# A change to a kernel

A Trainium2 kernel in raw Bass. Each change is traced through the code before it is run; then its result is given, and at the end why.

## The inputs

From the reference program:

~~~python
kernel_name = 'mk_conv_attn_hybrid_d2_conv_nchw256_r4_ddac19'
~~~

The reference program's inputs, by name, type and shape:

~~~text
x: float32 [4, 64, 56, 56]
L0_conv_w1c: float32 [32, 64]
L0_conv_b1c: float32 [32]
L0_conv_w2c: float32 [32, 64]
L0_conv_b2c: float32 [32]
L0_conv_w3c: float32 [64, 64]
L0_conv_b3c: float32 [64]
L0_conv_bn1_g: float32 [32]
L0_conv_bn1_b: float32 [32]
L0_conv_bn1_m: float32 [32]
L0_conv_bn1_v: float32 [32]
L0_conv_cw1: float32 [32, 32]
L0_conv_bn2_g: float32 [32]
L0_conv_bn2_b: float32 [32]
L0_conv_bn2_m: float32 [32]
L0_conv_bn2_v: float32 [32]
L0_conv_cw2: float32 [8, 32]
L0_conv_cw2_b: float32 [8]
L1_attn_att_w: float32 [192]
L1_attn_z_w: float32 [64, 128]
L1_attn_z_b: float32 [64]
L1_attn_r_w: float32 [64, 128]
L1_attn_r_b: float32 [64]
L1_attn_f_w: float32 [64, 128]
L1_attn_f_b: float32 [64]
L1_ffn_Wg: float32 [64, 8]
L1_ffn_bg: float32 [8]
L1_ffn_W1: float32 [8, 64, 256]
L1_ffn_b1: float32 [8, 256]
L1_ffn_W2: float32 [8, 256, 64]
L1_ffn_b2: float32 [8, 64]
~~~

## The kernel

This version passes the check below. Parts that the changes do not touch are left out, as marked.

~~~python
from contextlib import ExitStack
import numpy as np
import concourse.bass as bass
from concourse import mybir
F32 = mybir.dt.float32
F16 = mybir.dt.float16
ALU = mybir.AluOpType
ACT = mybir.ActivationFunctionType
AX = mybir.AxisListType
B, C, H, W = 4, 64, 56, 56
PIX = H * W
PAIRS = B // 2
# ... lines 13 to 15 left out
NH, SP = 8, 8
NQ = 4
ROWS = 8
CH = ROWS * W
NCH = H // ROWS
# ... lines 21 to 30 left out
    at, out = 0, {}
# ... lines 32 to 42 left out
def conv_prepare(nc, x, consts, tok_c, cst, tok, x1, x2p, x3st, x3_dram, x3_sent):
    with ExitStack() as ctx:
        def sb(name, shape, dt=F32):
            return ctx.enter_context(nc.sbuf_tensor(name, shape, dt))
        def sem(name):
            return ctx.enter_context(nc.semaphore(name))
# ... lines 49 to 54 left out
        var = sb("cp_var", [128, PAIRS])
# ... lines 56 to 60 left out
        psx = ctx.enter_context(nc.psum_tensor("cp_psx", [128, 2, 4, BANK], F32))
# ... lines 62 to 80 left out
        def mat(name, i=0, n=128):
            a = CONV_COLS[name][0] + i * n
            return cst[:, a:a + n]
# ... lines 84 to 106 left out
                def link(ins):
                    n[0] += 1
                    ins.then_inc(dve, 1)
                    v.wait_ge(dve, n[0])
# ... lines 111 to 200 left out
def conv_main(nc, x, cst, front, win, x3_dram, x3_sent, conv_out, tres_in, last_in, early_added):
    with ExitStack() as ctx:
# ... lines 203 to 206 left out
        def sem(name):
            return ctx.enter_context(nc.semaphore(name))
        QCH = CH // NQ
        EXT = QCH // 2
        ND, RING = 3, 18
        diff = sb("cm_diff", [128, ND, NQ, CH])
        hid = sb("cm_hid", [128, 2, B, CH])
        lg = sb("cm_lg", [128, RING, CH])
# ... lines 215 to 254 left out
        def mat(name, n=128):
            a = CONV_COLS[name][0]
            return cst[:, a:a + n]
# ... lines 258 to 521 left out
TT = 128
NT = -(-PIX // TT)
LAST = PIX - (NT - 1) * TT
GROUP = 4
NG = -(-NT // GROUP)
E, HID = 8, 256
HT = E * HID // 128
EP = E // 2
# ... lines 530 to 536 left out
TVEC = {n: i for i, n in enumerate(["keep", "one", "wa", "wb", "wc", "bz", "br", "bf"])}
# ... lines 538 to 541 left out
def columns_of(k):
    return slice(k * CH, (k + 1) * CH) if isinstance(k, int) else bass.ds(k * CH, CH)
def tile_tokens(n):
    return TT if n < NT - 1 else LAST
def group_tiles(g):
    return range(GROUP * g, min(NT, GROUP * (g + 1)))
def attention(nc, tok, tres, xa, xhat, xT, xs, vh, vl, wa, attn, early_added, last_in, t1_dram, in_t, rden_dram):
    with ExitStack() as ctx:
# ... lines 550 to 553 left out
        def sem(name):
            return ctx.enter_context(nc.semaphore(name))
# ... lines 556 to 561 left out
        DP, DN = 16, CH // 16
# ... lines 563 to 571 left out
        halves = sb("at_halves", [DP, 2, DN])
        den = sb("at_den", [DP, DN])
        var = sb("at_var", [128, PAIRS, 2 * NT])
# ... lines 575 to 577 left out
        sq = flat[:, 0:NT * 128].rearrange("p (n c) -> p n c", c=128)
        hi = [attn[:, B - PAIRS + t, :].bitcast(F16)[:, 0:PIX] for t in range(PAIRS)]
        lo = [attn[:, B - PAIRS + t, :].bitcast(F16)[:, PIX:2 * PIX] for t in range(PAIRS)]
# ... lines 581 to 593 left out
        var_done = sem("at_var_done")
# ... lines 595 to 598 left out
        back_out = sem("at_back_out")
        hi_done = sem("at_hi_done")
        ready = sem("at_ready")
        chain = sem("at_chain")
        split = sem("at_split")
# ... lines 604 to 617 left out
        exp_done = sem("at_exp_done")
        sum_done = sem("at_sum_done")
# ... lines 620 to 626 left out
        def mat(name, i=0, n=128):
            a = TOK_COLS[name][0] + i * n
            return tok[:, a:a + n]
# ... lines 630 to 646 left out
        def before(b, q, n):
# ... lines 648 to 650 left out
        def back_bank(t, g):
            if t == 0:
                return ps_a if g % 2 else ps_m[:, RB - 1, :]
            return ps_s[:, 1, g % 2, :]
        def sum_rows(m):
            return slice(64, 128) if m % 2 == 0 else slice(0, 64)
        def group_rows(g):
            return tile_tokens(group_tiles(g)[-1])
# ... lines 659 to 663 left out
        with nc.Block() as block:
            @block.sync
            def _(sp):
# ... lines 667 to 670 left out
                def stack(t):
                    sp.wait_ge(stored[t], 16)
                    sp.wait_ge(split, NG + t)
                    for i in range(2):
                        part = slice(64 * i, 64 * i + 64)
                        sp.dma_start(xs[0:64, 2 * t + i, :], hi[t][part, :]).then_inc(spread[2 * t + i], 16)
                        sp.dma_start(xs[64:128, 2 * t + i, :], lo[t][part, :]).then_inc(spread[2 * t + i], 16)
# ... lines 678 to 734 left out
            def _(pe):
# ... lines 736 to 811 left out
                def body(b, q, i, par):
# ... lines 813 to 858 left out
            def _(act):
# ... lines 860 to 863 left out
                def body(b, q, i, par):
# ... lines 865 to 890 left out
                def turn_out(t, g):
                    tiles = group_tiles(g)
                    w = group_rows(g)
                    here = slice(tiles[0], tiles[-1] + 1)
# ... lines 895 to 901 left out
                def turn_back_out(t, g):
                    at = group_columns(g)
                    bank = back_bank(t, g)[:, 0:at.stop - at.start]
                    act.wait_ge(back, t * NG + g + 1)
                    act.copy(xhat[:, t, at], bank).then_inc(back_out, 1)
                    if t == 0:
                        act.activation(hi[t][:, at], bank, ACT.Identity, bias=vec("one"),
                                       scale=vec("keep")).then_inc(hi_done, 1)
                def first_half(t):
                    act.wait_ge(back_out, (t + 1) * NG)
                    act.activation(hi[t], xhat[:, t, :], ACT.Identity, bias=vec("one"),
                                   scale=vec("keep")).then_inc(hi_done, 1)
# ... lines 914 to 923 left out
            def _(v):
                n = [0]
                def link(ins):
                    n[0] += 1
                    ins.then_inc(chain, 1)
                    v.wait_ge(chain, n[0])
# ... lines 930 to 936 left out
                def by_row(tile, g):
                    tiles = group_tiles(g)
                    return tile[0:group_rows(g), tiles[0]:tiles[-1] + 1, :].rearrange("p n (i c) -> p (n i) c", i=2)
                def add(t):
# ... lines 941 to 949 left out
                def normalize(t, g):
                    at = by_row(xT[:, t, :, :], g)
                    v.wait_ge(rstd_done, t * NG + g + 1)
                    v.tensor_tensor(at, at, rstd[0:group_rows(g), t, rows(g)].unsqueeze(2).broadcast_to(list(at.shape)),
                                    ALU.mult).then_inc(normed, 1)
                def lower(g):
                    at = group_columns(g)
                    v.wait_ge(hi_done, g + 1)
                    v.scalar_tensor_tensor(out=lo[0][:, at], in0=back_bank(0, g)[:, 0:at.stop - at.start],
                                           scalar=vec("keep"), in1=hi[0][:, at], op0=ALU.mult,
                                           op1=ALU.subtract).then_inc(split, 1)
                def second_half(t):
                    v.wait_ge(hi_done, NG + t)
                    v.scalar_tensor_tensor(out=lo[t], in0=xhat[:, t, :], scalar=vec("keep"), in1=hi[t],
                                           op0=ALU.mult, op1=ALU.subtract).then_inc(split, 1)
# ... lines 965 to 974 left out
                for i in range(2):
                    part = slice(64 * i, 64 * i + 64)
# ... lines 977 to 980 left out
                for i in range(2):
                    part = slice(64 * i, 64 * i + 64)
                    v.tensor_copy(proj[part, i, 63:64], vec("wa")[part])
# ... lines 984 to 998 left out
                def block_out(n, par):
                    v.wait_ge(sum_done, n * SL + SL)
                    v.wait_ge(divided, n + 1)
                    v.tensor_copy(stage[:, par, :], ps_a[:, 0:CH]).then_inc(sums_out, 1)
                def invert(n):
                    v.wait_ge(gathered, (n + 1) * 32)
                    v.tensor_tensor(den[:, :], halves[:, 0, :], halves[:, 1, :], ALU.add).then_inc(den_summed, 1)
                    v.wait_ge(den_summed, n + 1)
                    v.reciprocal(den[:, :], den[:, :]).then_inc(inverted, 1)
                def body(b, q, i, par):
                    step = (b, q) if isinstance(q, int) else None
                    for e in range(RO):
                        if b < B:
                            v.wait_ge(rough_done, i * RO + e + 1)
                            v.tensor_reduce(mpart[:, e // NCH, e % NCH:e % NCH + 1], ps_m[0:NORM, e % RB, 0:CH],
                                            AX.X, ALU.max).then_inc(rough_max, 1)
# ... lines 1015 to 1027 left out
                    if b < B:
                        v.wait_ge(rough_max, i * RO + RO)
                        v.tensor_reduce(mtop[:, :], mpart[:, :, :], AX.X, ALU.max).then_inc(top_done, 1)
# ... lines 1031 to 1040 left out
def gates_and_experts(nc, tok, ffn_c, wa, xhat, xT, attn, tres, in_t, t1_dram, out):
    with ExitStack() as ctx:
        def sb(name, shape, dt=F32):
            return ctx.enter_context(nc.sbuf_tensor(name, shape, dt))
        def sem(name):
            return ctx.enter_context(nc.semaphore(name))
        R = NT * 2
        NHB = 8
# ... lines 1049 to 1056 stand in the diff
        wt = sb("wt", [128, PAIRS, PIX], F16)
        hb = sb("ge_hb", [128, 2])
        var = sb("ge_var", [128, R])
        rstd = sb("ge_rstd", [128, R])
        mhalf = sb("ge_mhalf", [128, R])
        lg = sb("ge_lg", [128, R, E])
        eq = sb("ge_eq", [128, R, E])
        one1 = sb("ge_one1", [128, R, E])
        best = sb("ge_best", [128, 4, R])
        hid = sb("ge_hid", [128, NHB, CH])
        wide = sb("ge_wide", [128, CH])
        part = sb("ge_part", [128, EP, CH])
# ... lines 1069 to 1083 stand in the diff
            return hidden_banks(b, k)[j % len(hidden_banks(b, k))]
        def back_bank(t, g):
            return ps[:, 4] if t == 0 else ps_n[:, 0]
# ... lines 1087 to 1091 left out
        tanh_done = sem("ge_tanh_done")
        used = sem("ge_used")
        dve = sem("ge_dve")
        wt_zero = sem("ge_wt_zero")
# ... lines 1096 to 1099 left out
        var_done = sem("ge_var_done")
        rstd_done = sem("ge_rstd_done")
        normed = sem("ge_normed")
        back = sem("ge_back")
        back_out = sem("ge_back_out")
        hi_done = sem("ge_hi_done")
        split = sem("ge_split")
# ... lines 1107 to 1113 stand in the diff
        w_out = sem("ge_w_out")
        h_done = sem("ge_h_done")
# ... lines 1116 to 1119 left out
        part_done = sem("ge_part_done")
        sum_done = sem("ge_sum_done")
        total_done = sem("ge_total_done")
        res_done = sem("ge_res_done")
        sent = sem("ge_sent")
        def mat(name, i=0, n=128):
            cols, tile = (FFN_COLS, ffn) if name in FFN_COLS else (TOK_COLS, tok)
            a = cols[name][0] + i * n
            return tile[:, a:a + n]
        def vec(name):
            a = TOK_COLS["tvec"][0] + TVEC[name]
            return tok[:, a:a + 1]
        def group_rows(g):
# ... lines 1133 to 1147 stand in the diff
                        k = pair * 2 + i
                        body(b, k, b * NCH + k, (b, pair * 2 + i - 1))
        with nc.Block() as block:
            @block.sync
# ... lines 1152 to 1164 stand in the diff
                                 tres[64 * i:64 * i + 64, b // 2, columns_of(k)]).then_inc(sent, 16)
                units(sp, body)
                sp.wait_ge(sent, 16 * UNITS)
            @block.tensor
# ... lines 1169 to 1179 stand in the diff
                def gate_sums(n):
                    (t, k), j = divmod(n // 3, NCH), n % 3
                    pe.wait_ge(input_done, n + 1)
# ... lines 1183 to 1189 stand in the diff
                def turn(t, g):
                    at, n = tokens_of(g)
                    pe.wait_ge(used, t * NCH + min(NCH, -(-(at + n) // CH)))
# ... lines 1193 to 1199 stand in the diff
                                        tres[:, t, n * TT:n * TT + w], mat("centre"), start=True, stop=True)
# ... lines 1201 to 1207 stand in the diff
                        ins = pe.transpose(back_bank(t, g)[:, (n % GROUP) * TT:(n % GROUP) * TT + w],
                                           xT[0:w, t, n, :], mat("ident")[0:w, 0:w])
                    ins.then_inc(back, 1)
                def logits(t, g):
                    pe.wait_ge(back_out, t * NG + g + 1)
# ... lines 1213 to 1219 left out
                def turn_weights(t, g):
                    pe.wait_ge(w_done, t + 1)
                    if g >= 2:
                        pe.wait_ge(w_out, t * NG + g - 1)
                    for n in group_tiles(g):
                        w = tile_tokens(n)
                        ins = pe.transpose(ps_n[0:16, g % 2, n % GROUP * TT:n % GROUP * TT + w],
# ... lines 1227 to 1258 stand in the diff
                    ep = j // HP2
                    n, a, h = order(ep)[j % HP2]
                    if j % HP2 == 0 and (before or ep >= 2):
                        pe.wait_ge(part_done, u * EP + ep - 1)
                    pe.wait_ge(gelu_done, u * HT + j + 1)
                    ins = pe.matmul(ps_o[64 * a:64 * a + 64, ep % 2, 0:CH], mat("w2", n, C), hid[:, j % NHB, :],
                                    start=(h == 0), stop=(h == 1), tile_position=(0, 64 * a))
# ... lines 1266 to 1271 stand in the diff
                    pe.matmul(ps_w[:, 0:CH], spread16[:, s * 128:(s + 1) * 128], wt[:, b // 2, columns_of(k)],
                              start=True, stop=True).then_inc(wide_done, 1)
                def body(b, k, u, before):
# ... lines 1275 to 1281 stand in the diff
                        for h, w in enumerate((w1h, w1l)):
# ... lines 1283 to 1292 stand in the diff
                        for j in group:
                            hidden(j)
# ... lines 1295 to 1298 left out
                        for j in group:
                            if j >= HP2:
                                outer(j - HP2, u, before)
                            elif before:
                                outer(HT - HP2 + j, u - 1, True)
                        if HP2 + 2 in group and before:
# ... lines 1305 to 1311 stand in the diff
                    pe.matmul(ps_t[64 * i:64 * i + 64, 0:CH], mat("fold", 0, C), total[:, 1, :], start=True,
# ... lines 1313 to 1319 stand in the diff
                    outer(j, UNITS - 1, True)
                fold(B - 1, UNITS - 1)
            @block.scalar
            def _(act):
# ... lines 1324 to 1332 stand in the diff
                    tiles = group_tiles(g)
                    w = group_rows(g)
                    here = slice(tiles[0], tiles[-1] + 1)
# ... lines 1336 to 1387 stand in the diff
                    for j in range(HT):
                        n = order(j // HP2)[j % HP2][0]
                        act.wait_ge(h_done, u * HT + j + 1)
                        if before or j >= NHB:
                            act.wait_ge(o_done, u * EP + j // HP2 - 1)
# ... lines 1393 to 1400 stand in the diff
                n_dve = [0]
                def link(ins):
                    n_dve[0] += 1
                    ins.then_inc(dve, 1)
                    v.wait_ge(dve, n_dve[0])
# ... lines 1406 to 1412 stand in the diff
                    link(v.scalar_tensor_tensor(out=f, in0=f, scalar=1.0, in1=z, op0=ALU.add, op1=ALU.mult))
                    link(v.tensor_tensor(r, r, f, ALU.add))
                    v.scalar_tensor_tensor(out=tres[:, t, at], in0=r, scalar=0.5, in1=tres[:, t, at],
                                           op0=ALU.mult, op1=ALU.add).then_inc(used, 1)
                def by_row(tile, g):
                    tiles = group_tiles(g)
                    return tile[0:group_rows(g), tiles[0]:tiles[-1] + 1, :].rearrange("p n (i c) -> p (n i) c", i=2)
# ... lines 1420 to 1426 stand in the diff
                    at = by_row(xT[:, t, :, :], g)
# ... lines 1428 to 1436 stand in the diff
                        p = TT if a == 0 else LAST
                        bg = mat("bg", 0, 2 * E)[0:p].unsqueeze(1).broadcast_to([p, w - a, 2 * E])
                        ins = v.tensor_tensor(lg[0:p, 2 * a:2 * w, :].rearrange("p (n i) e -> p n (i e)", i=2),
                                              logit_bank(t)[0:p, 16 * a:16 * w].rearrange("p (n c) -> p n c", c=16),
                                              bg, ALU.add)
# ... lines 1442 to 1466 stand in the diff
                def weights_out(t, g):
                    at, n = tokens_of(g)
                    v.wait_ge(w_half, t * NG + g + 1)
                    v.tensor_tensor(wt[32:48, t, at:at + n], ps_n[0:16, g % 2, 0:n], wt[0:16, t, at:at + n],
                                    ALU.subtract).then_inc(w_out, 1)
# ... lines 1472 to 1517 stand in the diff
                        if before or ep >= 1:
                            v.wait_ge(part_done, u * EP + ep)
                        v.tensor_copy(wide[:, :], ps_w[:, 0:CH]).then_inc(wide_out, 1)
                        v.wait_ge(o_done, u * EP + ep + 1)
                        v.wait_ge(wide_out, u * EP + ep + 1)
                        if ep == 1 and before:
                            residual(*before, u - 1)
                        if before:
                            v.wait_ge(sum_done, u * 3)
# ... lines 1527 to 1534 stand in the diff
                    v.wait_ge(total_done, u + 1)
                    v.tensor_tensor(at, at, ps_t[64 * i:64 * i + 64, 0:CH], ALU.add).then_inc(res_done, 1)
# ... lines 1537 to 1539 left out
            def _(pool):
                def root(t, g):
                    w = group_rows(g)
# ... lines 1543 to 1578 stand in the diff
    tok = np.zeros((128, TOK_N), f)
# ... lines 1580 to 1582 left out
        at = cols[name][0] + i * a.shape[1]
# ... lines 1584 to 1621 left out
    v[:, TVEC["wa"]] = np.tile(a[:C], 2)
# ... lines 1623 to 1628 left out
def build(nc, x, conv_c, tok_c, ffn_c, out):
# ... lines 1630 to 1633 left out
    with ExitStack() as whole:
# ... lines 1635 to 1641 left out
        wa = sb("wa", [128, 3 * C])
# ... lines 1643 to 1655 left out
        xhat = second_window(win)
        with nc.sbuf_tensor("attn", [128, B, PIX], F32) as attn:
# ... lines 1658 to 1666 left out
        at = CONV_COLS[name][0] + i * a.shape[1]
# ... lines 1668 to 1723 left out
~~~

## The check

Each version is built for the chip and then run in the instruction-level simulator with its race detector on. The run must end, and the outputs must be finite and agree with the reference within bounds. A version can fail by a data race, a semaphore race, a deadlock, NaN or inf, wrong values, a read of memory that it has not written, or a refusal by the build. The simulator fills memory that was never written with NaN and refuses most reads of bytes that still belong to an earlier tile.

## Change 1, to the kernel above

~~~diff
--- before.py
+++ after.py
@@ -1049,8 +1049,11 @@
         NB = PAIRS * NCH
         UNITS = B * NCH
         HP2 = HT // EP
-        WIDE_AT = 5
-        TURN_D, BACK_D = 2, 5
+        HALF = 4 * GROUP * TT
+        EARLY, SECOND_AT, WIDE_AT = 2, 6, 12
+        PLAIN = NCH + EARLY
+        TURN_D, BACK_D = 3, 6
+        FRONT = NG + BACK_D + 1
         ffn = sb("ffn", [128, FFN_N])
         w1h = sb("w1h", [128, E * HID], F16)
         w1l = sb("w1l", [128, E * HID], F16)
@@ -1069,15 +1072,27 @@
         total = sb("ge_total", [128, 2, CH])
         spread16 = sb("ge_spread16", [128, 2 * EP * 128], F16)
         ps = ctx.enter_context(nc.psum_tensor("ge_ps", [128, 8, BANK], F32))
-        g3 = hid[:, 0:6, :].rearrange("p (g j) n -> p g j n", j=3)
         own = [attn[:, 2 * t:2 * t + 2, :].rearrange("p b n -> p (b n)") for t in range(PAIRS)]
-        sq = [own[t][:, 0:NT * 128].rearrange("p (n c) -> p n c", c=128) for t in range(PAIRS)]
+        spent = own[0][:, PIX:PIX + 6 * CH].rearrange("p (j n) -> p j n", n=CH)
+        sq = [own[t][:, 0:(NT - 1) * 128].rearrange("p (n c) -> p n c", c=128) for t in range(PAIRS)]
         own16 = [own[t].bitcast(F16).rearrange("p (b n) -> p b n", b=4) for t in range(PAIRS)]
         hi = [own16[t][:, 2, :] for t in range(PAIRS)]
         lo = [own16[t][:, 3, :] for t in range(PAIRS)]
         ps_o, ps_w, ps_t, ps_n = ps[:, 2:4], ps[:, 4], ps[:, 5], ps[:, 6:8]
         def narrow(b, k):
-            return b == 0 and k < WIDE_AT
+            return b < 2 and b * NCH + k < WIDE_AT
+        def gate_tile(t, k, j):
+            if t == 0:
+                return hid[:, 3 * (k % 2) + j, :]
+            if k == 0:
+                return part[:, j, :]
+            if k == 1:
+                return total[:, j - 1, :] if j else part[:, EP - 1, :]
+            return spent[:, 3 * (k % 2) + j, :]
+        def gate_bank(n):
+            return ps[:, n % 4] if n < 3 * PLAIN else ps_n[:, n % 2]
+        def cut(p):
+            return slice(0, HALF) if p == 0 else slice(HALF, PIX)
         def hidden_banks(b, k):
             return (0, 1) if narrow(b, k) else (0, 1, 6, 7)
         def hidden_bank(b, k, j):
@@ -1107,7 +1122,7 @@
         stacked = [sem(f"ge_stacked{t}") for t in range(PAIRS)]
         logits_done = sem("ge_logits_done")
         diff_done = sem("ge_diff_done")
-        exp_done = sem("ge_exp_done")
+        share_done = sem("ge_share_done")
         w_done = sem("ge_w_done")
         w_turned = sem("ge_w_turned")
         w_half = sem("ge_w_half")
@@ -1133,15 +1148,18 @@
             return tile_tokens(group_tiles(g)[-1])
         def rows_of(g):
             return slice(2 * GROUP * g, min(R, 2 * GROUP * (g + 1)))
+        def squares(t, g):
+            at = group_tiles(g)[0] if g < NG - 1 else 0
+            return sq[t][0:group_rows(g), at:at + len(group_tiles(g)), :]
         def tokens_of(g):
             tiles = group_tiles(g)
             return tiles[0] * TT, sum(tile_tokens(n) for n in tiles)
         def order(ep):
             return [((2 * ep + a) * 2 + h, a, h) for h in range(2) for a in range(2)]
         def units(eng, body):
-            for k in range(NCH):
-                body(0, k, k, (0, k - 1) if k else None)
-            for b in range(1, B):
+            for u in range(2 * NCH):
+                body(*divmod(u, NCH), u, divmod(u - 1, NCH) if u else None)
+            for b in range(2, B):
                 body(b, 0, b * NCH, (b - 1, NCH - 1))
                 with eng.Fori(0, NCH // 2) as pair:
                     for i in (1, 2):
@@ -1152,13 +1170,19 @@
             def _(sp):
                 sp.dma_start(ffn[:, :], ffn_c).then_inc(ffn_in, 16)
                 sp.dma_start(tres[:, 1, :], t1_dram[1]).then_inc(in_t[1], 16)
-                for t in range(PAIRS):
-                    sp.wait_ge(split, t + 1)
+                def stack(t, p):
+                    sp.wait_ge(split, t * NG + (4 if p == 0 else NG))
+                    at = cut(p)
                     for i in range(2):
                         part_i = slice(64 * i, 64 * i + 64)
-                        sp.dma_start(own16[t][0:64, i, :], hi[t][part_i, :]).then_inc(stacked[t], 16)
-                        sp.dma_start(own16[t][64:128, i, :], lo[t][part_i, :]).then_inc(stacked[t], 16)
+                        sp.dma_start(own16[t][0:64, i, at], hi[t][part_i, at]).then_inc(stacked[t], 16)
+                        sp.dma_start(own16[t][64:128, i, at], lo[t][part_i, at]).then_inc(stacked[t], 16)
+                for p in range(2):
+                    stack(0, p)
                 def body(b, k, u, before):
+                    if (b, k) == (1, NCH - 1):
+                        for p in range(2):
+                            stack(1, p)
                     sp.wait_ge(res_done, u + 1)
                     i = b % 2
                     sp.dma_start(bass.AP(tensor=out.tensor, offset=b * C * PIX + k * CH, ap=[[PIX, C], [1, CH]]),
@@ -1169,11 +1193,15 @@
             def _(pe):
                 def gate_input(n):
                     (t, k), j = divmod(n // 3, NCH), n % 3
-                    if n >= 4:
+                    if n >= 3 * PLAIN + 2:
+                        pe.wait_ge(tanh_done, n - 1)
+                    elif n == 3 * PLAIN:
+                        pe.wait_ge(w_out, NG)
+                    elif n >= 4 and n < 3 * PLAIN:
                         pe.wait_ge(tanh_done, n - 3)
                     for i in range(2):
                         part = slice(64 * i, 64 * i + 64)
-                        ins = pe.matmul(ps[part, n % 4, 0:CH], mat("wx", 2 * j + i, C)[part, :],
+                        ins = pe.matmul(gate_bank(n)[part, 0:CH], mat("wx", 2 * j + i, C)[part, :],
                                         xhat[part, t, columns_of(k)], start=True, stop=False,
                                         tile_position=(64 * i, 64 * i))
                     ins.then_inc(input_done, 1)
@@ -1183,7 +1211,7 @@
                     for i in range(2):
                         part = slice(64 * i, 64 * i + 64)
                         other = slice(64 - 64 * i, 128 - 64 * i)
-                        ins = pe.matmul(ps[part, n % 4, 0:CH], wa[other, j * C:(j + 1) * C],
+                        ins = pe.matmul(gate_bank(n)[part, 0:CH], wa[other, j * C:(j + 1) * C],
                                         attn[other, 2 * t + 1, columns_of(k)], start=False, stop=True,
                                         tile_position=(64 - 64 * i, 64 * i))
                     ins.then_inc(gate_done, 1)
@@ -1193,7 +1221,7 @@
                     if g >= 2:
                         pe.wait_ge(turned_out, t * NG + g - 1)
                     elif t > 0:
-                        pe.wait_ge(w_out, t * NG)
+                        pe.wait_ge(tanh_done, 3 * NB)
                     for n in group_tiles(g):
                         w = tile_tokens(n)
                         ins = pe.matmul(ps_n[0:w, g % 2, (n % GROUP) * 128:(n % GROUP) * 128 + 128],
@@ -1201,7 +1229,9 @@
                     ins.then_inc(turned, 1)
                 def turn_back(t, g):
                     pe.wait_ge(normed, t * NG + g + 1)
-                    if g >= 1:
+                    if g >= 1 and t == 0:
+                        pe.wait_ge(split, g)
+                    elif g >= 1:
                         pe.wait_ge(back_out, t * NG + g)
                     for n in group_tiles(g):
                         w = tile_tokens(n)
@@ -1227,32 +1257,41 @@
                                            lg[0:w, 2 * n:2 * n + 2, :].rearrange("p r e -> p (r e)"),
                                            mat("ident")[0:w, 0:w])
                     ins.then_inc(w_turned, 1)
-                for i in range(NB):
-                    for n in range(3 * i, 3 * i + 3):
-                        gate_input(n)
-                        if n >= 1:
-                            gate_sums(n - 1)
-                    if i == NB - 1:
-                        gate_sums(3 * NB - 1)
+                for i in range(FRONT):
+                    if i < PLAIN:
+                        for n in range(3 * i, 3 * i + 3):
+                            gate_input(n)
+                            if n > 3 * i:
+                                gate_sums(n - 1)
+                        gate_sums(3 * i + 2)
                     if 0 <= i - TURN_D < NG:
                         turn(0, i - TURN_D)
                     if 0 <= i - BACK_D < NG:
                         turn_back(0, i - BACK_D)
                     if i == BACK_D + 1:
                         pe.wait_ge(ffn_in, 16)
-                    if 0 <= i - BACK_D - 1 < NG:
+                    if i > BACK_D:
                         logits(0, i - BACK_D - 1)
-                for g in range(NG):
-                    turn_weights(0, g)
-                def aside(k, j):
-                    if k == 0 and j % 2 == 0 and j // 2 < NG:
+                def aside(u, j):
+                    for at, groups in (((0, 0), (0, 1)), ((0, 2), (2, 3)), ((0, 6), (4, 5)), ((0, 10), (6,))):
+                        if (u, j) == at:
+                            for g in groups:
+                                turn_weights(0, g)
+                    if 1 <= u <= NCH - EARLY and j in (0, 4, 8, 12):
+                        n = 3 * (PLAIN + u - 1) + j // 4
+                        if j < 12:
+                            gate_input(n)
+                        if j > 0:
+                            gate_sums(n - 1)
+                    if u == SECOND_AT and j % 2 == 0 and j // 2 < NG:
                         turn(1, j // 2)
-                    if k == 2 and j % 2 == 0 and j // 2 < NG:
+                    if u == SECOND_AT + 2 and j % 2 == 0 and j // 2 < NG:
                         turn_back(1, j // 2)
-                    if k == 2 and j % 2 == 1 and j >= 3:
+                    if u == SECOND_AT + 2 and j % 2 == 1 and j >= 3:
                         logits(1, (j - 3) // 2)
-                    for at, groups in (((3, 14), (0, 1)), ((4, 2), (2, 3)), ((4, 6), (4, 5)), ((4, 10), (6,))):
-                        if (k, j) == at:
+                    for at, groups in (((SECOND_AT + 4, 6), (0, 1)), ((SECOND_AT + 4, 10), (2, 3)),
+                                       ((SECOND_AT + 4, 14), (4, 5)), ((SECOND_AT + 5, 2), (6,))):
+                        if (u, j) == at:
                             for g in groups:
                                 turn_weights(1, g)
                 def outer(j, u, before):
@@ -1266,6 +1305,8 @@
                     if j % HP2 == HP2 - 1:
                         ins.then_inc(o_done, 1)
                 def weights(b, k, u, ep):
+                    if b == 0 and ep == 0:
+                        pe.wait_ge(w_out, min(NG, (columns_of(k).stop - 1) // (GROUP * TT) + 1))
                     if ep >= 1 or not (isinstance(u, int) and u == 0):
                         pe.wait_ge(wide_out, u * EP + ep)
                     s = (b % 2) * EP + ep
@@ -1275,7 +1316,7 @@
                     def hidden(j):
                         n = order(j // HP2)[j % HP2][0]
                         behind = len(hidden_banks(b, k))
-                        if b == 0 and k == WIDE_AT and j < 4:
+                        if isinstance(u, int) and u == WIDE_AT and j < 4:
                             behind = 2
                         if before or j >= behind:
                             pe.wait_ge(gelu_done, u * HT + j - behind + 1)
@@ -1283,10 +1324,12 @@
                             ins = pe.matmul(ps[:, hidden_bank(b, k, j), 0:CH], w[:, n * 128:(n + 1) * 128],
                                             own16[b // 2][:, b % 2, columns_of(k)], start=(h == 0), stop=(h == 1))
                         ins.then_inc(h_done, 1)
-                    if b % 2 == 0 and isinstance(k, int) and k == 0:
-                        pe.wait_ge(stacked[b // 2], 64)
-                    if b == 0 and k in (0, WIDE_AT):
-                        pe.wait_ge(w_out, NG if k == 0 else 2 * NG)
+                    if b == 0 and k in (0, 4):
+                        pe.wait_ge(stacked[0], 64 if k == 0 else 128)
+                    if b == 2 and isinstance(k, int):
+                        pe.wait_ge(stacked[1], 128)
+                    if isinstance(u, int) and u == WIDE_AT:
+                        pe.wait_ge(w_out, 2 * NG)
                     size = 2 if narrow(b, k) else HP2
                     for first in range(0, HT, size):
                         group = range(first, first + size)
@@ -1305,7 +1348,7 @@
                             fold(before[0], u - 1)
                         if narrow(b, k):
                             for j in group:
-                                aside(k, j)
+                                aside(u, j)
                 def fold(b, u):
                     i = b % 2
                     pe.wait_ge(sum_done, u * 3 + 3)
@@ -1313,7 +1356,7 @@
                               stop=True, tile_position=(0, 64 * i)).then_inc(total_done, 1)
                 pe.wait_ge(cast, 2)
                 pe.wait_ge(w1l_done, 1)
-                pe.wait_ge(tanh_done, 3 * NB)
+                pe.wait_ge(tanh_done, 3 * PLAIN)
                 units(pe, body)
                 weights(B - 1, NCH - 1, UNITS - 1, EP - 1)
                 for j in range(HT - HP2, HT):
@@ -1324,9 +1367,11 @@
                 def tanh(t, k, j):
                     g = t * NCH + k
                     act.wait_ge(gate_done, 3 * g + j + 1)
-                    if j == 0 and g >= 2:
+                    if j == 0 and (2 <= g < NCH or k >= EARLY + 2):
                         act.wait_ge(used, g - 1)
-                    act.activation(g3[:, g % 2, j, :], ps[:, (3 * g + j) % 4, 0:CH], ACT.Tanh,
+                    elif j == 0 and t == 1 and k == EARLY:
+                        act.wait_ge(stacked[0], 128)
+                    act.activation(gate_tile(t, k, j), gate_bank(3 * g + j)[:, 0:CH], ACT.Tanh,
                                    bias=vec("bz") if j == 0 else hb[:, j - 1:j],
                                    scale=1.0 if j == 0 else 0.5).then_inc(tanh_done, 1)
                 def turn_out(t, g):
@@ -1336,52 +1381,55 @@
                     bank = ps_n[0:w, g % 2, 0:128 * len(tiles)]
                     act.wait_ge(turned, t * NG + g + 1)
                     act.copy(xT[0:w, t, here, :].rearrange("p n c -> p (n c)"), bank)
-                    act.activation(sq[t][0:w, here, :].rearrange("p n c -> p (n c)"), bank,
+                    if g == NG - 1:
+                        act.wait_ge(var_done, t * NG + 1)
+                    act.activation(squares(t, g).rearrange("p n c -> p (n c)"), bank,
                                    ACT.Square).then_inc(turned_out, 1)
                 def turn_back_out(t, g):
                     at, n = tokens_of(g)
                     act.wait_ge(back, t * NG + g + 1)
                     act.copy(xhat[:, t, at:at + n], back_bank(t, g)[:, 0:n]).then_inc(back_out, 1)
-                def first_half(t):
-                    act.wait_ge(back_out, (t + 1) * NG)
-                    act.copy(hi[t], xhat[:, t, :]).then_inc(hi_done, 1)
-                def weight_exp(t):
+                    if t == 0:
+                        act.copy(hi[t][:, at:at + n], back_bank(t, g)[:, 0:n]).then_inc(hi_done, 1)
+                def share(t):
                     act.wait_ge(diff_done, t + 1)
-                    act.activation(best[:, 2, :], best[:, 1, :], ACT.Exp).then_inc(exp_done, 1)
+                    act.activation(best[:, 2, :], best[:, 1, :], ACT.Tanh, scale=0.5).then_inc(share_done, 1)
                 def weights_half(t, g):
                     at, n = tokens_of(g)
                     act.wait_ge(w_turned, t * NG + g + 1)
                     act.copy(wt[0:16, t, at:at + n], ps_n[0:16, g % 2, 0:n]).then_inc(w_half, 1)
                 act.wait_ge(dve, 1)
-                for i in range(NB):
-                    for j in range(3):
-                        tanh(*divmod(i, NCH), j)
+                for i in range(FRONT):
+                    if i < PLAIN:
+                        for j in range(3):
+                            tanh(*divmod(i, NCH), j)
                     if 0 <= i - TURN_D < NG:
                         turn_out(0, i - TURN_D)
                     if 0 <= i - BACK_D < NG:
                         turn_back_out(0, i - BACK_D)
-                    if i == 3:
+                    if i == 4:
                         act.wait_ge(ffn_in, 16)
                         act.copy(w1h[:, :], mat("w1", 0, E * HID)).then_inc(cast, 1)
-                    if i == 4:
+                    if i == 5:
                         act.copy(spread16[:, :], mat("spread", 0, 2 * EP * 128)).then_inc(cast, 1)
-                    if i == BACK_D + NG:
-                        first_half(0)
-                weight_exp(0)
+                share(0)
                 act.wait_ge(wt_zero, 2)
-                for g in range(NG):
-                    weights_half(0, g)
-                def aside(k, j):
-                    if k == 0 and j % 2 == 1 and j // 2 < NG:
+                def aside(u, j):
+                    for at, groups in (((0, 1), (0, 1)), ((0, 3), (2, 3)), ((0, 7), (4, 5)), ((0, 11), (6,))):
+                        if (u, j) == at:
+                            for g in groups:
+                                weights_half(0, g)
+                    if 1 <= u <= NCH - EARLY and j in (5, 9, 13):
+                        tanh(1, EARLY + u - 1, (j - 5) // 4)
+                    if u == SECOND_AT and j % 2 == 1 and j // 2 < NG:
                         turn_out(1, j // 2)
-                    if k == 2 and j % 2 == 1 and j // 2 < NG:
+                    if u == SECOND_AT + 2 and j % 2 == 1 and j // 2 < NG:
                         turn_back_out(1, j // 2)
-                    if (k, j) == (3, 1):
-                        first_half(1)
-                    if (k, j) == (3, 11):
-                        weight_exp(1)
-                    for at, groups in (((3, 15), (0, 1)), ((4, 3), (2, 3)), ((4, 7), (4, 5)), ((4, 11), (6,))):
-                        if (k, j) == at:
+                    if (u, j) == (SECOND_AT + 4, 5):
+                        share(1)
+                    for at, groups in (((SECOND_AT + 4, 7), (0, 1)), ((SECOND_AT + 4, 11), (2, 3)),
+                                       ((SECOND_AT + 4, 15), (4, 5)), ((SECOND_AT + 5, 3), (6,))):
+                        if (u, j) == at:
                             for g in groups:
                                 weights_half(1, g)
                 def body(b, k, u, before):
@@ -1393,8 +1441,8 @@
                         act.activation(hid[:, j % NHB, :], ps[:, hidden_bank(b, k, j), 0:CH], ACT.Gelu,
                                        bias=mat("b1", n, 1)).then_inc(gelu_done, 1)
                         if narrow(b, k):
-                            aside(k, j)
-                act.wait_ge(used, NB)
+                            aside(u, j)
+                act.wait_ge(used, NCH)
                 units(act, body)
             @block.vector
             def _(v):
@@ -1406,7 +1454,7 @@
                 def residual_of_gates(t, k):
                     g = t * NCH + k
                     at = columns_of(k)
-                    z, r, f = (g3[:, g % 2, j, :] for j in range(3))
+                    z, r, f = (gate_tile(t, k, j) for j in range(3))
                     v.wait_ge(in_t[t], 16)
                     v.wait_ge(tanh_done, 3 * (g + 1))
                     v.scalar_tensor_tensor(out=r, in0=r, scalar=1.0, in1=xhat[:, t, at], op0=ALU.add, op1=ALU.mult)
@@ -1420,7 +1468,8 @@
                 def variance(t, g):
                     w = group_rows(g)
                     v.wait_ge(turned_out, t * NG + g + 1)
-                    link(v.tensor_reduce(var[0:w, rows_of(g)], by_row(sq[t], g), AX.X, ALU.add))
+                    link(v.tensor_reduce(var[0:w, rows_of(g)],
+                                         squares(t, g).rearrange("p n (i c) -> p (n i) c", i=2), AX.X, ALU.add))
                     v.tensor_scalar(var[0:w, rows_of(g)], var[0:w, rows_of(g)], 1.0 / C, EPS, ALU.mult,
                                     ALU.add).then_inc(var_done, 1)
                 def normalize(t, g):
@@ -1428,9 +1477,11 @@
                     v.wait_ge(rstd_done, t * NG + g + 1)
                     v.tensor_tensor(at, at, rstd[0:group_rows(g), rows_of(g)].unsqueeze(2).broadcast_to(list(at.shape)),
                                     ALU.mult).then_inc(normed, 1)
-                def second_half(t):
-                    v.wait_ge(hi_done, t + 1)
-                    v.tensor_tensor(lo[t], xhat[:, t, :], hi[t], ALU.subtract).then_inc(split, 1)
+                def lower(g):
+                    at, n = tokens_of(g)
+                    v.wait_ge(hi_done, g + 1)
+                    v.tensor_tensor(lo[0][:, at:at + n], back_bank(0, g)[:, 0:n], hi[0][:, at:at + n],
+                                    ALU.subtract).then_inc(split, 1)
                 def biased(t):
                     v.wait_ge(logits_done, (t + 1) * NG)
                     for a, w in ((0, NT - 1), (NT - 1, NT)):
@@ -1442,25 +1493,24 @@
                     link(ins)
                 def wide_best(i):
                     return best[:, i, :].unsqueeze(2).broadcast_to([128, R, E])
-                def largest(i, out):
+                def largest(i):
+                    link(v.tensor_reduce(best[:, i, :], lg[:, :, :], AX.X, ALU.max))
+                def ranked(i):
                     rank = mat("rank", 0, E).unsqueeze(1).broadcast_to([128, R, E])
-                    link(v.tensor_reduce(best[:, i, :], lg[:, :, :], AX.X, ALU.max))
                     link(v.tensor_tensor(eq[:, :, :], lg[:, :, :], wide_best(i), ALU.is_equal))
                     link(v.tensor_tensor(eq[:, :, :], eq[:, :, :], rank, ALU.mult))
                     link(v.tensor_reduce(best[:, 3, :], eq[:, :, :], AX.X, ALU.max))
-                    link(v.tensor_tensor(out, eq[:, :, :], wide_best(3), ALU.is_equal))
                 def first_expert():
-                    largest(0, one1[:, :, :])
+                    link(v.tensor_tensor(one1[:, :, :], eq[:, :, :], wide_best(3), ALU.is_equal))
                     link(v.scalar_tensor_tensor(out=lg[:, :, :], in0=one1[:, :, :], scalar=-3.0e38, in1=lg[:, :, :],
                                                 op0=ALU.mult, op1=ALU.add))
                 def second_expert():
-                    largest(1, eq[:, :, :])
+                    link(v.tensor_tensor(eq[:, :, :], eq[:, :, :], wide_best(3), ALU.is_equal))
                     v.tensor_tensor(best[:, 1, :], best[:, 1, :], best[:, 0, :], ALU.subtract).then_inc(diff_done, 1)
                 def weights(t):
-                    v.wait_ge(exp_done, t + 1)
-                    link(v.tensor_scalar(best[:, 3, :], best[:, 2, :], 1.0, None, ALU.add))
-                    link(v.reciprocal(best[:, 0, :], best[:, 3, :]))
-                    link(v.tensor_tensor(best[:, 1, :], best[:, 2, :], best[:, 0, :], ALU.mult))
+                    v.wait_ge(share_done, t + 1)
+                    v.tensor_scalar(best[:, 0, :], best[:, 2, :], -0.5, 0.5, ALU.mult, ALU.add)
+                    link(v.tensor_scalar(best[:, 1, :], best[:, 2, :], 0.5, 0.5, ALU.mult, ALU.add))
                     v.tensor_tensor(one1[:, :, :], one1[:, :, :], wide_best(0), ALU.mult)
                     link(v.tensor_tensor(eq[:, :, :], eq[:, :, :], wide_best(1), ALU.mult))
                     v.tensor_tensor(lg[:, :, :], one1[:, :, :], eq[:, :, :], ALU.add).then_inc(w_done, 1)
@@ -1472,46 +1522,65 @@
                 a = TOK_COLS["tvec"][0] + TVEC["br"]
                 link(v.tensor_scalar(hb[:, :], tok[:, a:a + 2], 0.5, None, ALU.mult))
                 v.memset(lg[:, :, :], 0.0)
-                for i in range(NB):
-                    residual_of_gates(*divmod(i, NCH))
+                for i in range(FRONT):
+                    if i > BACK_D:
+                        lower(i - BACK_D - 1)
+                    if i < NCH:
+                        residual_of_gates(0, i)
                     if 0 <= i - TURN_D < NG:
                         variance(0, i - TURN_D)
                     if 0 <= i - TURN_D - 1 < NG:
                         normalize(0, i - TURN_D - 1)
-                    if i == 5:
+                    if i == BACK_D + 1:
                         v.wait_ge(cast, 1)
                         v.tensor_tensor(w1l[:, :], mat("w1", 0, E * HID), w1h[:, :], ALU.subtract).then_inc(w1l_done, 1)
-                    if i == BACK_D + NG:
-                        biased(0)
-                        first_expert()
+                biased(0)
+                largest(0)
+                ranked(0)
+                first_expert()
+                largest(1)
+                ranked(1)
                 second_expert()
                 weights(0)
                 v.wait_ge(wt_zero, 2)
-                for g in range(NG):
-                    weights_out(0, g)
-                def aside(k, ep):
-                    for at, groups in (((0, 1), (0, 1)), ((0, 2), (2, 3)), ((0, 3), (4, 5)), ((1, 0), (6,))):
-                        if (k, ep) == at:
+                residual_of_gates(1, 0)
+                weights_out(0, 0)
+                weights_out(0, 1)
+                residual_of_gates(1, 1)
+                def aside(u, ep):
+                    for at, groups in (((0, 0), (2, 3)), ((0, 1), (4, 5)), ((0, 2), (6,))):
+                        if (u, ep) == at:
+                            for g in groups:
+                                weights_out(0, g)
+                    if 2 <= u <= NCH - EARLY + 1 and ep == 0:
+                        residual_of_gates(1, EARLY + u - 2)
+                    n = SECOND_AT
+                    for at, groups in (((n, 1), (0, 1)), ((n, 2), (2, 3)), ((n, 3), (4, 5)), ((n + 1, 0), (6,))):
+                        if (u, ep) == at:
                             for g in groups:
                                 variance(1, g)
-                    for at, groups in (((1, 0), (0, 1)), ((1, 1), (2, 3)), ((1, 2), (4, 5)), ((1, 3), (6,))):
-                        if (k, ep) == at:
+                    for at, groups in (((n + 1, 0), (0, 1)), ((n + 1, 1), (2, 3)), ((n + 1, 2), (4, 5)), ((n + 1, 3), (6,))):
+                        if (u, ep) == at:
                             for g in groups:
                                 normalize(1, g)
-                    if (k, ep) == (2, 3):
+                    if (u, ep) == (n + 2, 3):
                         biased(1)
-                    if (k, ep) == (3, 0):
+                        largest(0)
+                    if (u, ep) == (n + 3, 0):
+                        ranked(0)
+                    if (u, ep) == (n + 3, 1):
                         first_expert()
-                    if (k, ep) == (3, 1):
+                        largest(1)
+                    if (u, ep) == (n + 3, 2):
+                        ranked(1)
+                    if (u, ep) == (n + 3, 3):
                         second_expert()
-                    if (k, ep) == (3, 2):
+                    if (u, ep) == (n + 4, 0):
                         weights(1)
-                    for at, groups in (((3, 3), (0, 1)), ((4, 0), (2, 3)), ((4, 1), (4, 5)), ((4, 2), (6,))):
-                        if (k, ep) == at:
+                    for at, groups in (((n + 4, 1), (0, 1)), ((n + 4, 2), (2, 3)), ((n + 4, 3), (4, 5)), ((n + 5, 0), (6,))):
+                        if (u, ep) == at:
                             for g in groups:
                                 weights_out(1, g)
-                    if (k, ep) == (5, 0):
-                        second_half(1)
                 def body(b, k, u, before):
                     for ep in range(EP):
                         v.wait_ge(wide_done, u * EP + ep + 1)
@@ -1527,8 +1596,8 @@
                         v.scalar_tensor_tensor(out=part[:, ep, :], in0=ps_o[:, ep % 2, 0:CH], scalar=mat("b2", ep, 1),
                                                in1=wide[:, :], op0=ALU.add,
                                                op1=ALU.mult).then_inc(part_done, 1)
-                        if b == 0:
-                            aside(k, ep)
+                        if narrow(b, k):
+                            aside(u, ep)
                 def residual(b, k, u):
                     i = b % 2
                     at = tres[64 * i:64 * i + 64, b // 2, columns_of(k)]
@@ -1543,36 +1612,39 @@
                     pool.wait_ge(var_done, t * NG + g + 1)
                     pool.tensor_tensor(rstd[0:w, rows_of(g)], var[0:w, rows_of(g)], mhalf[0:w, rows_of(g)],
                                        ALU.pow).then_inc(rstd_done, 1)
+                def halves(g):
+                    at, n = tokens_of(g)
+                    pool.wait_ge(back_out, NG + g + 1)
+                    pool.tensor_copy(hi[1][:, at:at + n], xhat[:, 1, at:at + n]).then_inc(hi_done, 1)
+                    pool.wait_ge(hi_done, NG + g + 1)
+                    pool.tensor_tensor(lo[1][:, at:at + n], xhat[:, 1, at:at + n], hi[1][:, at:at + n],
+                                       ALU.subtract).then_inc(split, 1)
+                def aside(u, n):
+                    if u == SECOND_AT:
+                        root(1, 2 * n)
+                        root(1, 2 * n + 1)
+                    if (u, n) == (SECOND_AT + 1, 0):
+                        root(1, NG - 1)
+                    if SECOND_AT + 3 <= u and 3 * (u - SECOND_AT - 3) + n < NG:
+                        halves(3 * (u - SECOND_AT - 3) + n)
+                pool.wait_ge(dve, 1)
                 pool.memset(mhalf[:, :], -0.5).then_inc(wt_zero, 1)
-                pool.wait_ge(wt_zero, 1)
+                pool.memset(wt[:, :, :].rearrange("p t n -> p (t n)").bitcast(F32), 0.0).then_inc(wt_zero, 1)
+                pool.wait_ge(wt_zero, 2)
                 for g in range(NG):
                     root(0, g)
-                pool.memset(wt[:, :, :], 0.0).then_inc(wt_zero, 1)
-                pool.wait_ge(wt_zero, 2)
-                pool.wait_ge(hi_done, 1)
-                pool.tensor_tensor(lo[0], xhat[:, 0, :], hi[0], ALU.subtract).then_inc(split, 1)
                 def body(b, k, u, before):
-                    if b == 0 and k == 1:
-                        root(1, NG - 1)
-                    pool.wait_ge(part_done, u * EP + 2)
-                    pool.tensor_tensor(total[:, 0, :], part[:, 0, :], part[:, 1, :], ALU.add).then_inc(sum_done, 1)
-                    if b == 0 and k == 0:
-                        root(1, 0)
-                        root(1, 1)
-                    pool.wait_ge(part_done, u * EP + 3)
-                    pool.wait_ge(sum_done, u * 3 + 1)
-                    pool.tensor_tensor(total[:, 0, :], total[:, 0, :], part[:, 2, :], ALU.add).then_inc(sum_done, 1)
-                    if b == 0 and k == 0:
-                        root(1, 2)
-                        root(1, 3)
-                    pool.wait_ge(part_done, u * EP + 4)
-                    pool.wait_ge(sum_done, u * 3 + 2)
-                    if before:
-                        pool.wait_ge(total_done, u)
-                    pool.tensor_tensor(total[:, 1, :], total[:, 0, :], part[:, 3, :], ALU.add).then_inc(sum_done, 1)
-                    if b == 0 and k == 0:
-                        root(1, 4)
-                        root(1, 5)
+                    for n in range(3):
+                        pool.wait_ge(part_done, u * EP + n + 2)
+                        if n == 2 and before:
+                            pool.wait_ge(total_done, u)
+                        if n > 0:
+                            pool.wait_ge(sum_done, u * 3 + n)
+                        out = total[:, n // 2, :]
+                        pool.tensor_tensor(out, part[:, 0, :] if n == 0 else total[:, 0, :], part[:, n + 1, :],
+                                           ALU.add).then_inc(sum_done, 1)
+                        if narrow(b, k):
+                            aside(u, n)
                 units(pool, body)
 def token_constants(w):
     f = np.float32
~~~

### Trace

1. The diff, in order.
 - Constants: HALF=2048, EARLY=2, SECOND_AT=6, WIDE_AT=12, PLAIN=9, TURN_D=3, BACK_D=6, FRONT=14.
 - Gate tiles: `hid` for pair 0; `part`, `total`, then `spent` (over `own[0]`) for pair 1. `sq` shrinks to 24 tiles.
 - Gate banks: 0-3 for n<27, then 6 and 7.
 - `exp_done` becomes `share_done`; `units` unrolls b<2.
 - SP: `stack(t, p)` splits the stacking into two column halves, all on `stacked[t]`.
 - PE: new waits, pair 1's gates moved into `aside`, `stacked[0]` awaited at 64 and 128.
 - ACT: `hi[0]` per group, tanh in place of exp.
 - DVE: `lower(g)`, expert selection split up, new schedule.
 - Pool: earlier `wt` memset, `halves(g)`, loop over n.

2. Are the gate banks reused safely? For 4<=n<27, `tanh_done >= n-3` means tanh n-4, the last user of bank n%4, has finished. n=27 (bank 7) waits `w_out >= 7`, after every `weights_out(0, g)` read. n=28 (bank 6) follows it on the PE queue. n>=29 waits `n-1`, so tanh n-2 is done. `turn(1, 0)` and `turn(1, 1)` sit behind `tanh_done >= 42`. Hidden units then use banks 0 and 1, released by `tanh_done >= 27`. The waits cover each bank.

3. Gate tiles. g=7 fills `part[:,0..2]`; g=8 fills `part[:,3]`, `total[:,0]` and `total[:,1]`. Both are first uses. DVE runs `residual_of_gates(1,0)` and `(1,1)` before its body writes `part`, and Pool writes `total` only after `part_done >= 2`, later in DVE's FIFO. k=2 overwrites `hi[0]`/`lo[0]` through `spent`, floats 3136 to 5823 of `own[0]`; ACT first waits `stacked[0] >= 128`, the full total of eight DMAs. k=4 waits `used >= 10`, which is k=2's residual. These orders hold.

4. Does `sq` collide with stacking? `sq[0]` is floats 0-3071, and the stacked rows cover 0-3135. `split >= 4` comes from `lower(3)` at DVE trip 10, while `variance(0,6)` ran at trip 9 with its reduce linked. Group 6 reuses columns 0-127 after `var_done >= t*NG+1`. So the squares have been read by then.

5. `hi[0]` overwrites `attn[:,1]`. The last pair 0 sums are n=20; ACT's trip 6 waits `gate_done >= 21` in tanh before `turn_back_out(0,0)`. In bank 4, `lower(g)` waits `hi_done >= g+1`, and the next `turn_back` waits `split >= g+1`. ACT and DVE therefore never meet PE there.

6. Can the front stall? PE trip 8 runs `turn(0,5)`, needing `used >= 7`, supplied by DVE trip 6. PE trip 7 needs `split >= 1`: `lower(0)` at DVE trip 7 waits `hi_done >= 1`, from ACT trip 6. At trip 13, `split >= 6` comes from `lower(5)` at trip 12. No cycle.

7. Unit 0. PE (0,0) turns weights 0 and 1 after `w_done >= 1`; ACT (0,1) halves them; DVE's two `weights_out` precede its body. (0,6) needs `w_out >= 4` for group 5, given by DVE (0,0) once PE's outer 0-3 finish in that same group of hidden units, before `aside`. (0,10) needs 5, given by DVE (0,1). The placement of `weights(...)` in the loop is left out, so its order is not claimed.

8. Units 6 to 12. ACT (6,13) waits `var_done >= 8` from DVE (6,1), whose outers 4-7 are issued by PE's group 10. `root(1,0)` follows `part_done >= 26`, and `variance(1,0)` comes right behind in DVE (6,1). `share(1)` at (10,5) waits `second_expert` at DVE (9,3), released by PE unit 10's group 2. `turn_weights(1,6)` at (11,2) needs `w_out >= 12`, given by DVE (10,3). Unit 12 waits 14; DVE (11,0) supplies the last. `halves` covers g=0-6 over units 9-11. These close.

9. Arithmetic: with d = second minus first, 0.5+0.5·tanh(d/2) equals e^d/(1+e^d), and 0.5-0.5·tanh(d/2) equals 1/(1+e^d). That matches the removed expressions. `wt` bitcast to F32 has an even element count, and Pool touches no PSUM in `halves`.

10. Now `stacked[0]`. SP runs `for p in range(2): stack(0, p)`. Half 0 issues four DMAs after `split >= 4`, each `.then_inc(stacked[t], 16)`. SP then waits only `split >= 7` and issues four more on the same semaphore. Is there a wait between the two halves on the first four DMAs? None is printed: `split` counts DVE's `lower`, not DMA completion.

11. PE's wait is `pe.wait_ge(stacked[0], 64 if k == 0 else 128)`. The value 64 is meant to stand for half 0, whose columns 0-2047 hold k=0 to 3 (k=3 ends at 1792). All eight DMAs may be in flight, since `lower(4)` to `lower(6)` depend on PE's front only and PE reaches the wait after that front. Three DMAs of half 0 and one of half 1 also make 64. PE would then read unfinished rows of `own16[0]`.

12. Does sharing the SP queue order them? The Trainium skill's DMA page says completion is not FIFO per issuing engine, and warns that two in-flight DMAs on one semaphore let a threshold pass before the earlier has landed. The eight increments are thus not ordered against the wait for 64. The removed code issued only four DMAs per semaphore and waited 64, the full total, so it had no such partial wait.

13. Is `stacked[1]` alike? Its only wait, `stacked[1] >= 128`, takes the full total, so it is sound. `split` and `hi_done` change producers from DVE/ACT to Pool, but Pool's increments follow `back_out >= 8`, well after the first seven of each.

14. Weighing: bank reuse, tile overlays and the slot waits close, and no deadlock appears in the printed schedule. The one fault is the partial wait for 64 on a semaphore that eight unordered DMAs increment. A detector of semaphore races should report it on any schedule; the stale read behind it is only possible on some. The forecast is a semaphore race, with a pass remaining if same-queue DMAs are modelled as completing in order.

Verdict before the run: it fails with a semaphore race (chance of passing: 27 in 100).

### Result

The version failed with a semaphore race.

~~~text
SemaphoreRace: SP (I-14663) increments semaphore 211:ge_stacked0 from 64 to 80 and is not ordered after PE (I-15072)'s wait for it >= 64, which can be met by SP (I-14658) (incremented it to 16), SP (I-14659) (incremented it to 32), SP (I-14660) (incremented it to 48), SP (I-14661) (incremented it to 64) and also by SP (I-14659) (incremented it to 32), SP (I-14660) (incremented it to 48), SP (I-14661) (incremented it to 64) and this update: on hardware the wait may pass after either.
~~~

## Trying a fix

Steps 10 to 12 found it: the 64-to-80 increment of `ge_stacked0` (SP I-14663) belongs to half 1, and PE (I-15072) waits for half 0's 64. Half 1 must follow half 0's completions; one wait inside `stack` supplies that for both pairs, without another semaphore.

~~~diff
--- before.py
+++ after.py
@@ -1173,4 +1173,6 @@
                 def stack(t, p):
                     sp.wait_ge(split, t * NG + (4 if p == 0 else NG))
+                    if p > 0:
+                        sp.wait_ge(stacked[t], 64)
                     at = cut(p)
                     for i in range(2):
~~~

Half 1's DMAs are issued only after all four increments that make 64, so each later increment is ordered after the ones PE counts. The waits for 128 still take the full total. SP waits only on DMAs already issued, so no cycle appears, and no semaphore is added. The remaining risk is a second fault hidden by this report, in the long new schedule or its left-out lines. Chance of passing: 85 in 100.

The patched version passed the check.

The run confirms that the added wait ends the reported race and that no further fault was reported in the simulator; the patched version was not run on a chip. It cures the fault but adds more order than needed: half 1's transfers no longer overlap half 0's. "Half 1 must follow half 0's completions" is too strong, since a semaphore per half would do. Pair 1 needed no wait, because its only printed wait takes the full 128.

## Why change 1 failed

The deciding rule is in the Trainium skill's DMA page: completion is not FIFO per issuing engine, and with two in-flight DMAs on one semaphore a threshold can pass before the earlier has landed. A chip could be harmed: PE could multiply rows of `own16[0]` that a late DMA has not yet written. That harm was not run here. Before the change, each semaphore took four DMAs and each wait was for all 64.

The trace in hindsight. The forecast was right, by the right cause; steps 10 to 12 decided it. Step 6 is false in "At trip 13, `split >= 6`": `turn_back(0, 6)` runs at `i - BACK_D` = 6, so trip 12, and `lower(5)` is at DVE trip 12; the absence of a cycle there stands. Step 1 is too broad in "pair 1's gates moved into `aside`": with `PLAIN` at 9, k=0 and k=1 of pair 1 stay in the front, and only k=2 to 6 move. Step 3 is false in "k=2 overwrites `hi[0]`/`lo[0]`": k=2 fills the first three tiles of `spent`, floats 3136 to 4479, all in `hi[0]`; k=3 fills floats 4480 to 5823 and reaches `lo[0]`, later in ACT's order, so the wait still covers both. Step 11 is false in "depend on PE's front only": `lower` waits for `hi_done`, which ACT increments. The patched version passing leaves no further fault reported by the checker in steps 2 to 9 and 13. Step 7 left the placement of `weights(...)` open because those lines are left out.

To carry over. When a transfer is split into parts that keep one semaphore, check each wait for a partial total: unless the later increments are ordered after that wait, or after the increments that it counts, they can meet it. Have the issuer wait for the earlier part's full count before it starts the later part, order the later part after the partial wait itself, or give each part its own semaphore if the parts should overlap.
